# A change to a kernel

A Trainium2 kernel in raw Bass. Each change is traced through the code before it is run; then its result is given, and at the end why.

## The inputs

From the reference program:

~~~python
kernel_name = 'mk_xattn_seq_d4_seqx_r8_43d06f'
~~~

The reference program's inputs, by name, type and shape:

~~~text
x: float32 [32, 64, 256]
ctx_2048: float32 [32, 64, 256]
mask_Bx1xSxS2_ff0: float32 [32, 1, 64, 64]
mask_1x1xSxS2_fc1: float32 [1, 1, 64, 64]
mask_Bx1xSxS2_ff1: float32 [32, 1, 64, 64]
L0_xattn_ln1_scale: float32 [256]
L0_xattn_ln1_offset: float32 [256]
L0_xattn_wq1: float32 [256, 2048]
L0_xattn_bq1: float32 [2048]
L0_xattn_wk1: float32 [256, 2048]
L0_xattn_bk1: float32 [2048]
L0_xattn_wv1: float32 [256, 2048]
L0_xattn_bv1: float32 [2048]
L0_xattn_wo1: float32 [2048, 256]
L0_xattn_bo1: float32 [256]
L0_xattn_bias_k1: float32 [1, 1, 16, 128]
L0_xattn_bias_v1: float32 [1, 1, 16, 128]
L0_xattn_ln2_scale: float32 [256]
L0_xattn_ln2_offset: float32 [256]
L0_xattn_wq2: float32 [256, 2048]
L0_xattn_bq2: float32 [2048]
L0_xattn_wk2: float32 [256, 2048]
L0_xattn_bk2: float32 [2048]
L0_xattn_wv2: float32 [256, 2048]
L0_xattn_bv2: float32 [2048]
L0_xattn_wo2: float32 [2048, 256]
L0_xattn_bo2: float32 [256]
L0_xattn_bias_k2: float32 [1, 1, 16, 128]
L0_xattn_bias_v2: float32 [1, 1, 16, 128]
L0_xattn_ln_mlp_scale: float32 [256]
L0_xattn_ln_mlp_offset: float32 [256]
L0_xattn_w_fc1: float32 [256, 1024]
L0_xattn_b_fc1: float32 [1024]
L0_xattn_w_fc2: float32 [1024, 256]
L0_xattn_b_fc2: float32 [256]
L1_xattn_Wq: float32 [256, 256]
L1_xattn_bq: float32 [256]
L1_xattn_Wk: float32 [256, 64]
L1_xattn_bk: float32 [64]
L1_xattn_Wv: float32 [256, 64]
L1_xattn_bv: float32 [64]
L1_xattn_Wo: float32 [256, 256]
L1_xattn_bo: float32 [256]
L1_xattn_gamma: float32 [256]
L1_xattn_beta: float32 [256]
L2_xattn_Wn: float32 [64, 64]
L2_xattn_bn: float32 [64]
L2_xattn_Wm: float32 [64, 64]
L2_xattn_bm: float32 [64]
L2_xattn_Wl: float32 [64, 64]
L2_xattn_bl: float32 [64]
L2_xattn_Wo: float32 [64, 64]
L2_xattn_bo: float32 [64]
L3_xattn_ln1_s: float32 [256]
L3_xattn_ln1_b: float32 [256]
L3_xattn_w_qkv: float32 [256, 768]
L3_xattn_b_qkv: float32 [768]
L3_xattn_w_ao: float32 [256, 256]
L3_xattn_b_ao: float32 [256]
L3_xattn_ln2_s: float32 [256]
L3_xattn_ln2_b: float32 [256]
L3_xattn_w_q: float32 [256, 256]
L3_xattn_b_q: float32 [256]
L3_xattn_w_kv: float32 [256, 512]
L3_xattn_b_kv: float32 [512]
L3_xattn_w_co: float32 [256, 256]
L3_xattn_b_co: float32 [256]
L3_xattn_ln3_s: float32 [256]
L3_xattn_ln3_b: float32 [256]
L3_xattn_w1: float32 [256, 1024]
L3_xattn_b1: float32 [1024]
L3_xattn_w2: float32 [1024, 256]
L3_xattn_b2: float32 [256]
~~~

## The kernel

This version passes the check below. Parts that the changes do not touch are left out, as marked.

~~~python
from contextlib import ExitStack
import numpy as np
import concourse.bass as bass
from concourse import mybir
F32 = mybir.dt.float32
F32R = mybir.dt.float32r
ALU = mybir.AluOpType
ACT = mybir.ActivationFunctionType
AX = mybir.AxisListType.X
P = 128
BATCH, SEQ, D = 32, 64, 256
TOK = BATCH * SEQ
NT = TOK // P
GT = 4
NG = NT // GT
GN = GT * P
CH = D // P
HB = P // SEQ
CROSSED_CONTEXT = True
class Chip:
# ... lines 21 to 24 left out
        self.ident = self.sb("ident", [P, P])
# ... lines 26 to 37 left out
    def ps(self, name, shape, stack):
        return stack.enter_context(self.nc.psum_tensor(name, shape, F32))
# ... lines 40 to 56 left out
def wide_attentions(chip, buffer, gain, mlp):
    nc = chip.nc
    H, K = 16, 128
    SCALE = 1.0 / float(np.sqrt(np.float32(K)))
    I = chip.inputs
    ATT = 2
# ... lines 63 to 66 left out
    BQ, BK, KEY, BV, VALUE = range(5)
    HP = 2
    PASSES = H // HP
# ... lines 70 to 75 left out
    with ExitStack() as stack:
# ... lines 77 to 84 left out
        bias_rows, bias_cols = sb("bias_rows", [H, ATT, 5, K]), sb("bias_cols", [P, 5, ATT * H])
# ... lines 86 to 101 left out
        weight_t = [sb(f"weight_t{p}", [P, GT // 2, HB, 2, SEQ]) for p in range(HP)]
# ... lines 103 to 106 left out
        o_ps = chip.ps("l0a_o_ps", [P, GT, D], stack)
# ... lines 108 to 111 left out
        half_banks = [o_ps[:, HP * x:HP * x + HP, :].rearrange("p t n -> p (t n)") for x in range(CH)]
# ... lines 113 to 115 left out
        bias_in, raw_in = [sem(f"bias_in{a}") for a in range(ATT)], [sem(f"raw_in{p}") for p in range(HP)]
# ... lines 117 to 127 left out
        q_made, k_made, v_made, s_made, t_made, c_made, o_made = (sem(f"{x}_made") for x in "qkvstco")
# ... lines 129 to 131 left out
        c_lo, top_done, shifted, total_done, inverse_done, weight_a, added = (
            sem(x) for x in ("c_lo", "top_done", "shifted", "total_done", "inverse_done", "weight_a", "added"))
        x_dram = I["x"].rearrange("b s d -> (b s) d").rearrange("(t p) d -> p t d", p=P)
        ctx_dram = I["ctx_2048"].rearrange("b s d -> (b s) d").rearrange("(t p) d -> p t d", p=P)
        def group_rows(g):
            return slice(g * GT, (g + 1) * GT)
        def group_columns(g):
            return slice(g * GN, (g + 1) * GN)
        def slot_number(i, u):
            return i * NG + u if isinstance(i, int) else None
        def first_use(S):
            if S is None or S // NG % PASSES:
                return None
            return S // NG // PASSES * NG + S % NG
        def next_pass_in(i, u):
# ... lines 147 to 154 stand in the diff
            slots(0, 0, True, False)
            for u in range(1, NG + 1):
                slots(0, u, True, True)
            with engine.Fori(1, PASSES - 1) as i:
                for u in range(1, NG + 1):
                    slots(i, u, True, True)
            for i in (PASSES - 1, PASSES):
                for u in range(1, NG + 1):
                    slots(i, u, True, True)
            with engine.Fori(PASSES + 1, LAST) as i:
# ... lines 165 to 168 left out
        with nc.Block() as block:
            @block.sync
            def _(sp):
                def fetch_w(a, cols, p):
                    for x, name in enumerate(("wq", "wk")):
                        sp.dma_start(raw[p][:, x, :, :], wt[a][name].rearrange("(c p) n -> p c n", p=P)[:, :, cols]).then_inc(raw_in[p], 16)
# ... lines 175 to 178 left out
                def fetch_biases(a):
                    for i, name in ((BQ, "bq"), (BK, "bk"), (BV, "bv")):
                        sp.dma_start(bias_rows[:, a, i, :], wt[a][name].rearrange("(h k) -> h k", k=K)).then_inc(bias_in[a], 16)
                    for i, name in ((KEY, "bias_k"), (VALUE, "bias_v")):
                        sp.dma_start(bias_rows[:, a, i, :], wt[a][name].rearrange("a b h k -> (a b h) k")).then_inc(bias_in[a], 16)
# ... lines 184 to 316 left out
            def _(pe):
# ... lines 318 to 334 left out
                def slots(i, u, this, prev, a=0):
# ... lines 336 to 341 left out
                    def project(x, p):
                        out, made = ((q_ps, q_made), (kt_ps, k_made))[x]
                        src = ((chip.h_hi, chip.h_lo), (chip.ctx_hi, chip.ctx_lo))[x]
# ... lines 345 to 360 left out
                    def attend(p):
# ... lines 362 to 407 left out
                    if this:
# ... lines 409 to 412 left out
                    if prev:
                        pe.wait_ge(weight_a, n)
                        if this:
                            pe.wait_ge(k_done, heads_before(1))
                        for x in range(HT // 2):
                            last = pe.transpose(kt_ps[:, x * P:(x + 1) * P], weight[:, 2 * x:2 * x + 2, :]
                                                .rearrange("p t k -> p (t k)"), chip.ident[:])
                        last.then_inc(t_made, 1)
                        if ending is not None:
                            pe.wait_ge(learned_done, n)
                            pe.transpose(s_banks[0][:, 0:P], learned_weight[:, group_rows(ending), :]
                                         .rearrange("p t w -> p (t w)"), chip.ident[:]).then_inc(learned_turned, 1)
                    if this:
# ... lines 426 to 430 left out
                    if prev:
                        if S in (1, 2):
                            pe.wait_ge(ctx_lo_done, {1: 7, 2: 8}[S])
                        if not this:
                            pe.wait_ge(v_done, heads_before(0))
                        pe.wait_ge(t_done, heads_before(-1))
                        attend(0)
                        pe.wait_ge(t_done, heads_before(0))
                        if this:
                            pe.wait_ge(q_done, heads_before(2))
                        attend(1)
                    if this:
# ... lines 443 to 449 stand in the diff
                        if S in VALUES:
                            pe.wait_ge(kept, GT * (VALUES[S] + 1))
                        if S == 3:
                            pe.wait_ge(cols_done, 2)
                        if ending is not None:
                            pe.wait_ge(learned_taken, endings(i, u))
                        for t in range(GT):
                            tok = slice(t * P, (t + 1) * P)
                            for x in range(HP):
                                if t == 0:
                                    pe.wait_ge(c_hi, heads_before(x - 1))
                                    pe.wait_ge(c_lo, heads_before(x - 1))
                                last = product(pe, o_ps[:, t, :], c[x][0][:, tok], c[x][1][:, tok],
                                               wo[0][:, x, :], wo[1][:, x, :], start=x == 0, stop=x == HP - 1 and ending is None)
# ... lines 464 to 470 stand in the diff
                            pe.wait_ge(shifted, n)
                        for p in range(HP):
                            for t in range(GT):
                                for b in range(HB):
                                    at = (t * HB + b) * SEQ
# ... lines 476 to 487 stand in the diff
                pe.wait_ge(ident_set, 2)
                pe.wait_ge(rows_in[0], 16)
                for ch in range(CH):
# ... lines 491 to 498 left out
            def _(act):
                def split_w(i, p):
                    act.wait_ge(raw_in[p], i * 32 + 32)
                    act.activation(w[p][0][:].rearrange("p x c k -> p (x c k)"),
                                   raw[p][:].rearrange("p x c k -> p (x c k)"), ACT.Copy).then_inc(w_hi_done, 1)
                def split_wv(i):
                    act.wait_ge(raw_v_in, i * 16 + 16)
                    act.activation(wv[0][:], raw_v[:], ACT.Copy).then_inc(wv_hi_done, 1)
                def take_context(g, ch):
                    act.wait_ge(ctx_turned, CH * g + ch + 1)
                    act.activation(chip.ctx_hi[:, ch, group_columns(g)], ctx_banks[CH * g + ch], ACT.Copy).then_inc(ctx_hi_done, 1)
# ... lines 510 to 517 left out
                def slots(i, u, this, prev, a=0):
# ... lines 519 to 557 left out
                    if prev:
                        act.wait_ge(t_made, n)
                        for p in range(HP):
                            for b in range(2):
                                half = slice(b * SEQ, (b + 1) * SEQ)
# ... lines 563 to 603 left out
            def _(dve):
# ... lines 605 to 634 left out
                def take_whole(m, ch, bank):
# ... lines 636 to 639 left out
                    dve.tensor_scalar(whole[:, ch, :], bank[:], gain[:, norm, 0, ch:ch + 1], gain[:, norm, 1, ch:ch + 1],
                                      ALU.mult, ALU.add).then_inc(x_whole_done, 1)
# ... lines 642 to 645 left out
                def spread_values(a):
# ... lines 647 to 651 left out
                    heads = slice(a * H, (a + 1) * H)
                    for r in range(0, P, VW):
                        dve.tensor_copy(spread_v[:, :, r], bias_cols[:, BV, heads])
                        diag = flat[:, r + 1:r + 1 + (P + 1) * (H - 1) + 1:P + 1]
                        last = dve.tensor_tensor(diag, bias_cols[:, VALUE, heads], bias_cols[:, BV, heads], ALU.subtract)
                    last.then_inc(spread_done, 1)
                def keep_values(a):
                    dve.wait_ge(values_done, a + 1)
                    dve.wait_ge(bo_in, 16 * ATT * (P // VW))
                    for t in range(GT):
                        r = slice(VW * t, VW * (t + 1))
                        dve.tensor_tensor(value_rows[r, t, :], o_ps[r, 0, :], bo_rows[r, a, :], ALU.add).then_inc(kept, 1)
# ... lines 664 to 673 stand in the diff
                        dve.wait_ge(s_made, n)
                        dve.tensor_reduce(top[:].rearrange("p (h t) -> p h t", h=HP), scored, AX, ALU.max).then_inc(top_done, 1)
                        dve.wait_ge(top_done, n)
                        if S != 1:
                            dve.wait_ge(exp_done, n - 1)
                        dve.tensor_tensor(by_head(logit[:]), scored, top[:].rearrange("p (h t a) -> p h t a", h=HP, a=1)
                                          .to_broadcast([P, HP, GT, SEQ + 1]), ALU.subtract).then_inc(shifted, 1)
                    if S == 1:
                        rest_of_context(2, 1)
                    if prev:
                        dve.wait_ge(exp_done, n)
                        dve.tensor_reduce(total[:], expd[:], AX, ALU.add).then_inc(total_done, 1)
                        dve.wait_ge(total_done, n)
                        dve.reciprocal(inverse[:], total[:]).then_inc(inverse_done, 1)
                        dve.wait_ge(inverse_done, n)
                        dve.tensor_tensor(weight[:], expd[:, :, 0:SEQ], inverse[:].rearrange("p (t a) -> p t a", a=1)
                                          .to_broadcast([P, HT, SEQ]), ALU.mult).then_inc(weight_a, 1)
                        column = i % PASSES * HP + 1 if isinstance(i, int) else i * HP + (1 - a * H)
# ... lines 692 to 699 stand in the diff
                        for ch in range(CH):
                            take_whole(TURNS[S], ch, half_banks[ch])
                    if S == 3:
                        take_biases(1)
                    if S is not None and S + 1 in TURNS:
# ... lines 705 to 707 left out
                        else:
                            dve.wait_ge(added, outputs_before(S))
# ... lines 710 to 712 left out
                    if prev:
# ... lines 714 to 716 left out
                    if next_pass_in(i, u):
                        split_wv(i + 1)
                    if S in SPREAD:
# ... lines 720 to 727 stand in the diff
                normalise(0)
                rest_of_context(0, 1)
                dve.wait_ge(gain_in[0], 32)
                for n, ch in enumerate((1, 0)):
# ... lines 732 to 734 left out
                    dve.tensor_scalar(whole[:, ch, :], first_banks[ch], gain[:, 0, 0, ch:ch + 1], gain[:, 0, 1, ch:ch + 1],
                                      ALU.mult, ALU.add).then_inc(x_whole_done, 1)
# ... lines 737 to 751 left out
def dense_mlp(chip, tag, function, prepared, out=None, turn=None, entry=None, late=None):
# ... lines 753 to 755 left out
    with ExitStack() as stack:
# ... lines 757 to 760 left out
        if entry is not None:
# ... lines 762 to 766 left out
            QUARTER = 2
            quarters = []
            for start in range(0, FC, QUARTER):
                cols, own = slice(start * P, (start + QUARTER) * P), slice(start, start + QUARTER)
# ... lines 771 to 800 left out
        hooks = turn(stack) if turn else {}
# ... lines 802 to 805 left out
        def group_rows(g):
            return slice(g * GT, (g + 1) * GT)
        with nc.Block() as block:
            @block.gpsimd
            def _(pool):
# ... lines 811 to 823 left out
                def rest_of_entry(n):
                    for c in range(CH):
                        pool.wait_ge(x_whole_done, CH * n + c + 1)
                        own = group_columns(n + 1)
# ... lines 828 to 950 left out
            def _(act):
# ... lines 952 to 960 left out
                def chunk(g, f):
# ... lines 962 to 970 left out
                    act.activation(hidden_hi[f % 2][:], hidden[f % 2][:], ACT.Copy).then_inc(hi_done, 1)
                def high_weights(f):
                    for m in range(len(quarters)):
                        if BEHIND[m] == f:
                            act.activation(quarters[m][1], quarters[m][0], ACT.Copy).then_inc(w_hi_done, 1)
# ... lines 976 to 988 left out
                if turn:
                    for g in range(1, NG):
                        for f in range(FC):
                            chunk(g, f)
                            if ENTRY.get(g) == f - 1:
# ... lines 994 to 1001 stand in the diff
                        for f in range(FC):
                            chunk(g, f)
            @block.vector
            def _(dve):
# ... lines 1006 to 1027 left out
                def take_whole(n):
                    for c in range(CH):
# ... lines 1030 to 1032 left out
                        dve.tensor_scalar(whole[:, c, :], turn_ps[:, c, :], entry[:, 0, c:c + 1], entry[:, 1, c:c + 1],
                                          ALU.mult, ALU.add).then_inc(x_whole_done, 1)
                def lows(g, done=None):
                    for f in range(LEAD, FC):
# ... lines 1037 to 1041 left out
                        if entry is not None and isinstance(g, int) and g == 0 and f in (2, 3):
                            measure_group(f - 1)
                        if late is not None and isinstance(g, int) and g == 0 and f == LATE + 1:
                            for c in range(CH):
# ... lines 1046 to 1053 stand in the diff
                            rest_of_turned(done)
                def output(g):
                    dve.wait_ge(b2_added, g + 1)
                    for t in range(GT):
                        if t < GT - 1:
                            dve.wait_ge(tile_made, g * (GT - 1) + t + 1)
                        else:
                            dve.wait_ge(used, g * FC + FC)
                        row = tile_of(chip.x, g * GT + t)
                        dve.tensor_tensor(row, out_ps[:, t, 0:D], row, ALU.add).then_inc(tile_free, 1)
                def between(g):
                    low(g + 1, 0)
                    output(g)
# ... lines 1067 to 1081 left out
                if turn:
# ... lines 1083 to 1096 left out
def mlp_weights(chip, tag, w1, b1, w2, b2, norm, keep):
# ... lines 1098 to 1118 left out
    def beside(found):
# ... lines 1120 to 1136 left out
        def scalar(act, k):
            i = piece_of(k)
            if i is not None:
                c, cols = pieces[i]
                if i == 0:
                    for free, count in found["place_free"]:
                        act.wait_ge(free, count)
                act.wait_ge(w1_in, 16 * (i + 1))
                act.activation(w1_hi[:, c, cols], raw1[:], ACT.Copy).then_inc(w1_hi_done, 1)
            for n, after in enumerate(AFTER):
                if k == after:
                    if n == 0:
                        act.wait_ge(w2_in, 16)
                        for free, count in found["context_free"]:
                            act.wait_ge(free, count)
                    own = slice(n * quarter, (n + 1) * quarter)
                    act.activation(w2_hi[:, own, :], raw2[:, own, :], ACT.Copy).then_inc(w2_hi_done, 1)
        def gpsimd(pool, k):
            for n, after in enumerate(AFTER):
                if k == after + 1:
                    own = slice(n * quarter, (n + 1) * quarter)
# ... lines 1158 to 1170 left out
def narrow_attention(chip, tag, heads, kv_heads, phases, score_scale, multiply, tensors, beside=None, place=None, ending=None):
    nc = chip.nc
    following = beside is not None
    HD = D // heads
    GROUPS = heads // kv_heads
    HALF = 64
    QB = D // P
    QS = 2 * QB
    PER = HALF // HD
    VC = kv_heads * HD
    KB = max(1, VC // P)
    CHUNK = 16
# ... lines 1183 to 1187 left out
    LAG = 3
    VR = 6
    BQ, BK, BV = 0, QB, QB + KB
    NV = BV + CH
# ... lines 1192 to 1205 left out
    def by_set(t):
        return t.rearrange("p (k s f) -> p s k f", s=QS, f=HD)
    def ordered(t):
        return t.rearrange("p (s k f) -> p s k f", s=QS, f=HD)
# ... lines 1210 to 1238 left out
    with ExitStack() as keep:
# ... lines 1240 to 1249 left out
        score = [given.take([P, CHUNK, SEQ]) if given and b < 2 else sb(f"score{b}", [P, CHUNK, SEQ]) for b in range(LAG)]
        top = [sb(f"top{b}", [P, CHUNK]) for b in range(LAG)]
        weight_t = sb("weight_t", [P, CHUNK // 2, P])
# ... lines 1253 to 1262 left out
        q_made, k_made, q_taken, k_taken, parts_act, parts_dve, value_made, value_taken, bo_added = (
            sem(s) for s in ("q_made", "k_made", "q_taken", "k_taken", "parts_act", "parts_dve", "value_made", "value_taken", "bo_added"))
# ... lines 1265 to 1267 left out
        turned_taken = [sem(f"turned_taken{i}") for i in range(2)]
# ... lines 1269 to 1273 left out
        ln_measured, ln_gathered, ln_spread_done, ln_inverse_done, ln_away_done, normed_done, normed_turned, h_hi_done, h_lo_done = (
            sem(s) for s in ("ln_measured", "ln_gathered", "ln_spread_done", "ln_inverse_done", "ln_away_done", "normed_done", "normed_turned",
                             "h_hi_done", "h_lo_done"))
# ... lines 1277 to 1293 left out
        with nc.Block() as block:
# ... lines 1295 to 1368 left out
            def _(pe):
# ... lines 1370 to 1388 left out
                def scores(s):
                    T = s // CT
# ... lines 1391 to 1429 left out
                def attend(c):
                    T = c // CT
# ... lines 1432 to 1455 left out
                def output(T):
                    wo = phases[T // NT]["w"]["o"]
                    pe.wait_ge(o_lo_done, T + 1)
                    for c in range(CH):
                        last = product(pe, out_ps[:, 1, :], o_t[0][:, c, :], o_t[1][:, c, :], wo[0][:, c, :], wo[1][:, c, :],
                                       start=c == 0, stop=c == CH - 1)
                    last.then_inc(out_made, 1)
# ... lines 1463 to 1590 left out
            def _(dve):
# ... lines 1592 to 1626 left out
                def add_output(T):
                    t = T % NT
                    dve.wait_ge(bo_added, T + 1)
                    dve.wait_ge(out_made, T + 1)
                    dve.tensor_tensor(chip.x[:, t, :], out_ps[:, 1, :], chip.x[:, t, :], ALU.add).then_inc(out_added, 1)
                    dve.wait_ge(out_added, T + 1)
                    measure(chip, dve, t).then_inc(ln_measured, 1)
# ... lines 1634 to 1664 left out
                for m in FIRST_DVE:
                    dve.wait_ge(k_taken, m // PER + 1)
                    out, in_, own = part(m, 0, kc)
                    dve.tensor_scalar(out, in_, own, None, ALU.mult).then_inc(parts_dve, 1)
                for s in range(SLOTS):
                    done, job, added = ended_tile(s), job_of(s), added_tile(s)
# ... lines 1671 to 1698 left out
def phase_weights(chip, tag, ph, stack, heads, kv_heads, head_mask, vb):
    HD = D // heads
    GROUPS = heads // kv_heads
    HALF = 64
    QS, QB = 2 * D // P, D // P
    VC = kv_heads * HD
    BQ, BK, BV = 0, QB, QB + 1
    NV = BV + CH
# ... lines 1707 to 1712 left out
    def by_set(t):
        return t.rearrange("p (k s f) -> p s k f", s=QS, f=HD)
    def ordered(t):
        return t.rearrange("p (s k f) -> p s k f", s=QS, f=HD)
    raw_q, raw_k, raw_v, raw_o = sbp("raw_q", [P, CH, D]), sbp("raw_k", [P, CH, VC]), sbp("raw_v", [P, CH, VC]), sbp("raw_o", [P, CH, D])
    set_q, set_k = sbp("set_q", [P, CH, D]), sbp("set_k", [P, CH, P])
    bias_in_rows, bias_rows = sbp("bias_in_rows", [1, D + 2 * VC]), sbp("bias_rows", [1, NV, P])
    bv_wide = sbp("bv_wide", [P, CH, P])
    head_pick, side_mask = sbp("head_pick", [P, 2, HALF // HD]), sbp("side_mask", [P, kv_heads])
    raw_in, mask_in, bias_in, bo_in, bias_spread, bias_turned, bias_ready, ordered_done, w_hi_done, w_lo_done, bv_spread, bv_used, bo_ready = (
        sem(s) for s in ("raw_in", "mask_in", "bias_in", "bo_in", "bias_spread", "bias_turned", "bias_ready",
                         "ordered_done", "w_hi_done", "w_lo_done", "bv_spread", "bv_used", "bo_ready"))
    bias_cols, bo_row = ph["bias_cols"], ph["bo_row"]
    splits = [(ph["w"][k], src) for k, src in (("v", raw_v), ("o", raw_o), ("q", set_q), ("k", set_k))]
    def sync(sp):
        for t, k in ((raw_q, "q"), (raw_k, "k"), (raw_v, "v"), (raw_o, "o")):
            sp.dma_start(t[:], chunked(ph[k][0])).then_inc(raw_in, 16)
        for start, n, k in ((0, D, "q"), (D, VC, "k"), (D + VC, VC, "v")):
            sp.dma_start(bias_in_rows[0:1, start:start + n], ph[k][1].rearrange("(a n) -> a n", a=1)).then_inc(bias_in, 16)
        sp.dma_start(ph["masks"][:], ph["mask"].rearrange("b a q k -> (b a q) k")
                     .rearrange("(t p) k -> p t k", p=P)).then_inc(mask_in, 16)
        sp.dma_start(bo_row[:], ph["o"][1].rearrange("(a n) -> a n", a=1).to_broadcast([P, D])).then_inc(bo_in, 16)
        sp.wait_ge(mask_in, 16)
# ... lines 1736 to 1763 stand in the diff
            dve.wait_ge(w_hi_done, i + 1)
            dve.tensor_tensor(w_[1][:], src[:], w_[0][:].bitcast(F32), ALU.subtract).then_inc(w_lo_done, 1)
    def tensor_bias(pe, cols_ps):
        pe.wait_ge(bias_spread, 1)
        for i in range(NV):
            last = pe.matmul(cols_ps[:, i:i + 1], bias_rows[0:1, i, :], chip.one[0:1, 0:1], start=True, stop=True)
        last.then_inc(bias_turned, 1)
    def vector_bias(dve, cols_ps):
        dve.wait_ge(bias_turned, 1)
        dve.tensor_copy(bias_cols[:], cols_ps[:, 0:NV]).then_inc(bias_ready, 1)
        dve.wait_ge(bias_ready, 1)
        dve.tensor_copy(bv_wide[:], bias_cols[:, BV:NV].rearrange("p (c a) -> p c a", a=1)
                        .to_broadcast([P, CH, P])).then_inc(bv_spread, 1)
# ... lines 1777 to 1781 left out
    def vector_output(dve, row_ps):
        dve.wait_ge(bv_used, 1)
        dve.wait_ge(bo_in, 16)
        dve.tensor_tensor(bo_row[:], row_ps[:, 0:D], bo_row[:], ALU.add).then_inc(bo_ready, 1)
    return dict(sync=sync, gpsimd=gpsimd, vector_order=vector_order, scalar=scalar, vector_split=vector_split,
                tensor_bias=tensor_bias, vector_bias=vector_bias, tensor_output=tensor_output, vector_output=vector_output)
def narrow_tensors(chip, tag, heads, kv_heads, phases, multiply, keep, place):
    HD = D // heads
    VC = kv_heads * HD
    KB = max(1, VC // P)
    VR = 6
    NV = D // P + KB + CH
# ... lines 1794 to 1812 left out
def ready_masks(chip, pool, tag, heads, kv_heads, head_pick, side_mask, head_mask, vb):
    HD = D // heads
# ... lines 1815 to 1825 left out
    side = side_mask[:].rearrange("p (m j) -> p m j", j=2)
# ... lines 1827 to 1845 left out
def last_raws(chip, tag, phases, room):
    def sem(name):
        return chip.sem(f"{tag}_{name}")
    QB = D // P
    PHS = range(len(phases))
    raw = [{k: room.take([P, CH, D]) for k in "qkvo"} for i in PHS]
    gain = [room.take([P, 2, CH]) for i in PHS]
    raw_in, gain_in, cols_in, offsets_made, bias_done = (sem(s) for s in ("raw_in", "gain_in", "cols_in", "offsets_made", "bias_done"))
# ... lines 1854 to 1884 left out
def last_weights(chip, tag, phases, score_scale, tensors, small, found, room):
    def sem(name):
        return chip.sem(f"{tag}_{name}")
    QB = D // P
    BV, NV = 2 * QB, 2 * QB + CH
    PHS = range(len(phases))
# ... lines 1891 to 1896 left out
    splits = [(i, k) for i in PHS for k in "kqvo"]
# ... lines 1898 to 1908 left out
    def scalar(act, s):
        if s == NT:
            for i, ph in enumerate(phases):
                for c in range(CH):
                    last = act.activation(bv_wide[:, i, c, :], chip.ident[:], ACT.Identity, bias=ph["bias_cols"][:, BV + c:BV + c + 1], scale=0.0)
                last.then_inc(wide_done, 1)
        for (i, k), slot in zip(splits, HI_SLOT):
            if slot == s:
                w = phases[i]["w"][k][0]
                if k in phases[i]["normed"]:
                    for c in range(CH):
                        last = act.activation(w[:, c, :], raw[i][k][:, c, :], ACT.Copy, scale=gain[i][:, 0, c:c + 1])
                else:
                    last = act.activation(w[:], raw[i][k][:], ACT.Copy)
                last.then_inc(w_hi_done, 1)
# ... lines 1924 to 1960 left out
    I = {k[9:]: v for k, v in chip.inputs.items() if k.startswith("L2_xattn_")}
# ... lines 1962 to 1986 left out
    I = {k[9:]: v for k, v in chip.inputs.items() if k.startswith("L0_xattn_")}
# ... lines 1988 to 2001 left out
    I = {k[9:]: v for k, v in chip.inputs.items() if k.startswith("L1_xattn_")}
# ... lines 2003 to 2014 left out
    I = {k[9:]: v for k, v in chip.inputs.items() if k.startswith("L3_xattn_")}
# ... lines 2016 to 2049 left out
def layer2(chip, last, given):
# ... lines 2051 to 2053 left out
    with ExitStack() as stack:
# ... lines 2055 to 2062 left out
        ln_rows = [sb(f"ln_rows{b}", [P, D]) for b in range(2)]
        measured, ln_gathered, ln_spread_done, ln_inverse_done, ln_away_done, ln_rows_done, ln_turned, h_hi_done, h_lo_done = (
# ... lines 2065 to 2068 left out
        def done_tile(n, later):
            return n - 3 - later if 0 <= n - 3 - later < NT else None
        normed = [sb(f"normed{b}", [P, 2, D]) for b in range(2)]
        maps = [sb(f"maps{b}", [P, 2, D]) for b in range(2)]
        value_t = [sb(f"value_t{b}", [P, CH, P]) for b in range(2)]
        top, total, inv = sb("top", [P, NB]), sb("total", [P, NB]), sb("inv", [P, NB])
        expd, weight = sb("expd", [P, NB, D]), sb("weight", [P, NB, D])
        weight_t = sb("weight_t", [P, HB, CH, D])
        attended = sb("attended", [P, D])
        conv_ps = chip.ps(f"{tag}_conv_ps", [P, 2, D], stack)
        value_ps = chip.ps(f"{tag}_value_ps", [P, 512], stack)
        score_ps = chip.ps(f"{tag}_score_ps", [P, HB, CH, D], stack)
        turned_ps = chip.ps(f"{tag}_turned_ps", [P, HB, CH, D], stack)
        mo_ps, out_ps = chip.ps(f"{tag}_mo_ps", [P, 512], stack), chip.ps(f"{tag}_out_ps", [P, 512], stack)
        normed_done, conv_made, value_made, maps_done, value_done, score_made, top_done, exp_done, inv_done, weight_a, weight_b = (
            sem(s) for s in ("normed_done", "conv_made", "value_made", "maps_done", "value_done", "score_made",
                             "top_done", "exp_done", "inv_done", "weight_a", "weight_b"))
        turned_taken = [sem(f"turned_taken{b}") for b in range(HB)]
        context_done = sem("context_done")
        turned, mo_made, mo_done, out_made, out_done = (
# ... lines 2089 to 2092 left out
        with nc.Block() as block:
# ... lines 2094 to 2097 left out
            def _(pe):
                def slot(n, j, conv, soft, attend, out):
                    u, v = j % 2, (j - 1) % 2
                    if soft:
                        pe.wait_ge(maps_done, n)
                        for b in range(HB):
                            if attend:
                                pe.wait_ge(exp_done, HB * (n - 2) + b + 1)
                            half = slice(b * SEQ, (b + 1) * SEQ)
                            for t in range(CH):
                                final = pe.matmul(score_ps[:, b, t, :], maps[v][half, 0, t * P:(t + 1) * P], maps[v][half, 1, :],
                                                 start=True, stop=True)
                            final.then_inc(score_made, 1)
# ... lines 2111 to 2115 left out
                    last["tensor"](pe, n, mo_ps)
                    if attend:
                        for b in range(HB):
                            pe.wait_ge((weight_a, weight_b)[b], n - 1)
                            for t in range(CH):
                                for c in range(CH):
                                    final = pe.transpose(turned_ps[:, b, c, t * P:(t + 1) * P],
                                                        weight[:, b * CH + t, c * P:(c + 1) * P], chip.ident[:])
                            final.then_inc(turned, 1)
                    if conv:
                        pe.wait_ge(normed_done, n + 1)
                        pe.wait_ge(context_done, n + 1)
# ... lines 2128 to 2143 stand in the diff
                            pe.wait_ge(h_lo_done, t)
                        if conv:
                            pe.wait_ge(value_done, n)
                        pe.wait_ge(ln_rows_done, t + 1)
                        for c in range(CH):
                            turn = pe.transpose(value_ps[:, D + c * P:D + (c + 1) * P], ln_rows[t % 2][:, c * P:(c + 1) * P], chip.ident[:])
                        turn.then_inc(ln_turned, 1)
                    if conv:
                        if soft:
                            pe.wait_ge(value_done, n)
                        for c in range(CH):
# ... lines 2155 to 2160 stand in the diff
                pe.wait_ge(w_ready, 1)
                tiles(slot)
            @block.gpsimd
            def _(pool):
                def spread_of_tile(t):
                    own = slice(t, t + 1)
                    pool.wait_ge(ln_gathered, t + 1)
                    pool.tensor_scalar(ln_spread[:, own], chip.x_moments[:, own, 1], 1e-5, None, ALU.add).then_inc(ln_spread_done, 1)
                    pool.wait_ge(ln_spread_done, 2 * t + 1)
                    pool.tensor_tensor(ln_inverse[:, own], ln_spread[:, own], chip.minus_half[:], ALU.pow).then_inc(ln_inverse_done, 1)
                    pool.wait_ge(ln_inverse_done, t + 1)
                    pool.tensor_tensor(ln_spread[:, own], chip.x_moments[:, own, 0], ln_inverse[:, own], ALU.mult).then_inc(ln_spread_done, 1)
                    pool.wait_ge(ln_spread_done, 2 * t + 2)
                    pool.tensor_scalar(ln_away[:, own], ln_spread[:, own], -1.0, None, ALU.mult).then_inc(ln_away_done, 1)
                def slot(n, j, conv, soft, attend, out):
                    if done_tile(n, 1) is not None:
                        spread_of_tile(done_tile(n, 1))
# ... lines 2178 to 2187 left out
            def _(act):
                def slot(n, j, conv, soft, attend, out):
                    u, v = j % 2, (j - 1) % 2
                    t = done_tile(n, 2)
                    if t is not None:
                        act.wait_ge(ln_away_done, t + 1)
                        if t > 1:
                            act.wait_ge(ln_turned, t - 1)
                        act.activation(ln_rows[t % 2][:], chip.x[:, t, :], ACT.Identity, bias=ln_away[:, t:t + 1],
                                       scale=ln_inverse[:, t:t + 1]).then_inc(ln_rows_done, 1)
                    if attend:
                        act.wait_ge(turned, HB * (n - 2) + 1)
                        act.activation(weight_t[:, 0, :, :].rearrange("p c t -> p (c t)"),
                                       turned_ps[:, 0, :, :].rearrange("p c t -> p (c t)"), ACT.Copy).then_inc(turned_taken[0], 1)
                    if soft:
                        for b in range(HB):
                            act.wait_ge(top_done, HB * (n - 1) + b + 1)
                            if attend:
                                act.wait_ge((weight_a, weight_b)[b], n - 1)
                            for i in range(b * CH, (b + 1) * CH):
# ... lines 2208 to 2219 stand in the diff
                            made = act.activation(weight[:, i, :], expd[:, i, :], ACT.Copy, scale=inv[:, i:i + 1])
                        made.then_inc(weight_b, 1)
                    if t is not None:
                        act.wait_ge(ln_turned, t + 1)
                        act.activation(columns_of(chip.h_hi, t), value_ps[:, D:2 * D].rearrange("p (c n) -> p c n", c=CH),
                                       ACT.Copy).then_inc(h_hi_done, 1)
# ... lines 2226 to 2228 left out
            def _(dve):
# ... lines 2230 to 2232 left out
                def slot(n, j, conv, soft, attend, out):
                    if conv:
                        if attend:
                            dve.wait_ge(value_made, n - 1)
                        prepare(n, j % 2)
                    t = done_tile(n, 1)
# ... lines 2239 to 2246 left out
                    t = done_tile(n, 3)
                    if t is not None:
                        dve.wait_ge(h_hi_done, t + 1)
                        dve.tensor_tensor(columns_of(chip.h_lo, t), value_ps[:, D:2 * D].rearrange("p (c n) -> p c n", c=CH),
                                          columns_of(chip.h_hi, t).bitcast(F32), ALU.subtract).then_inc(h_lo_done, 1)
                    last["vector"](dve, n, mo_ps)
# ... lines 2253 to 2262 left out
                    if conv:
                        dve.wait_ge(conv_made, n + 1)
                        for i in range(2):
                            final = dve.tensor_scalar(maps[j % 2][:, i, :], conv_ps[:, i, :], bias[:, i:i + 1], None, ALU.add)
                        final.then_inc(maps_done, 1)
                    if soft:
# ... lines 2269 to 2271 left out
                        for i in range(NB // 2):
                            final = dve.tensor_scalar(weight[:, i, :], expd[:, i, :], inv[:, i:i + 1], None, ALU.mult)
# ... lines 2274 to 2288 left out
        chip = Chip(nc, inputs, stack)
# ... lines 2290 to 2304 left out
~~~

## The check

Each version is built for the chip and then run in the instruction-level simulator with its race detector on. The run must end, and the outputs must be finite and agree with the reference within bounds. A version can fail by a data race, a semaphore race, a deadlock, NaN or inf, wrong values, a read of memory that it has not written, or a refusal by the build. The simulator fills memory that was never written with NaN and refuses most reads of bytes that still belong to an earlier tile.

## Change 1, to the kernel above

~~~diff
--- before.py
+++ after.py
@@ -147,8 +147,6 @@
             return u == NG - 1 and not (isinstance(i, int) and i == LAST)
         def ending_group(i, u):
             return u - 1 if isinstance(i, int) and i in (PASSES - 1, LAST) else None
-        def last_scores(S):
-            return S == ATT * PASSES * NG - 1
         def endings(i, u):
             return i // PASSES * NG + u
         def passes(engine, slots):
@@ -443,7 +441,7 @@
                         if S == 0:
                             pe.wait_ge(k_done, 1)
                         project(1, 1)
-                    def output():
+                    if prev:
                         pe.wait_ge(wo_split, i + 1)
                         if S in TURNS:
                             pe.wait_ge(x_whole_done, CH * (TURNS[S] + 1))
@@ -464,7 +462,7 @@
                             if ending is not None:
                                 last = pe.matmul(o_ps[:, t, :], weights_t[:], value_rows[:, t, :], start=False, stop=True)
                         last.then_inc(o_made, 1)
-                    def score():
+                    if this:
                         pe.wait_ge(q_done, heads_before(2))
                         pe.wait_ge(k_done, heads_before(2))
                         if prev:
@@ -476,12 +474,6 @@
                                     last = pe.matmul(s_ps[b * SEQ:(b + 1) * SEQ, p, t * (SEQ + 1):(t + 1) * (SEQ + 1)],
                                                      q[p][:, at:at + SEQ], k[p][:, t // 2 * 4 + b * 2 + t % 2, :], start=True, stop=True)
                         last.then_inc(s_made, 1)
-                    if prev and not last_scores(S):
-                        output()
-                    if this:
-                        score()
-                    if prev and last_scores(S):
-                        output()
                     if S == 0:
                         pe.wait_ge(ctx_lo_done, 5)
                         turn_context(2, 1)
@@ -664,10 +656,6 @@
                 def slots(i, u, this, prev, a=0):
                     n = i * NG + u
                     S = slot_number(i, u)
-                    def add_output(u, n):
-                        own = group_rows(u - 1)
-                        dve.wait_ge(o_made, n)
-                        dve.tensor_tensor(chip.x[:, own, :], o_ps[:], chip.x[:, own, :], ALU.add).then_inc(added, 1)
                     def by_head(t):
                         return t.rearrange("p (h t) k -> p h t k", h=HP)
                     if prev:
@@ -692,8 +680,6 @@
                         dve.tensor_tensor(learned_weight[:, group_rows(u - 1), bass.ds(column, HP)],
                                           expd[:, :, SEQ:SEQ + 1].rearrange("p (h t) a -> p t (h a)", h=HP),
                                           inverse[:].rearrange("p (h t) -> p t h", h=HP), ALU.mult).then_inc(learned_done, 1)
-                    if S is not None and S > 0 and last_scores(S - 1):
-                        add_output(u - 1, n - 1)
                     if S in (0, 1, 2):
                         rest_of_context(*((2, 0), (3, 0), (3, 1))[S])
                     if S in TURNS:
@@ -720,8 +706,10 @@
                         spread_values(SPREAD[S])
                     if S is not None and 1 <= S < 1 + NG:
                         measure_context(S - 1)
-                    if prev and not last_scores(S):
-                        add_output(u, n)
+                    if prev:
+                        own = group_rows(u - 1)
+                        dve.wait_ge(o_made, n)
+                        dve.tensor_tensor(chip.x[:, own, :], o_ps[:], chip.x[:, own, :], ALU.add).then_inc(added, 1)
                 dve.wait_ge(x_in[0], 16)
                 measure_group(0)
                 rest_of_context(0, 0)
@@ -994,8 +982,8 @@
                                 take_entry(g)
                             if f == 6:
                                 take_turned(g - 1)
-                            if g == 1 and f in (3, 7):
-                                hooks["scalar"](act, (f - 3) // 4)
+                            if g == 1 and f == 2:
+                                hooks["scalar"](act)
                     take_turned(NG - 1)
                 else:
                     with act.Fori(1, NG) as g:
@@ -1046,8 +1034,8 @@
                                 dve.wait_ge(late_hi, c + 1)
                                 dve.tensor_scalar(late_whole[:, c, :], late_ps[:, c, :], late[:, 0, c:c + 1], late[:, 1, c:c + 1],
                                                   ALU.mult, ALU.add).then_inc(late_whole_done, 1)
-                        if turn and g == 1 and f in range(2, 6):
-                            hooks["vector_order"](dve, f - 2)
+                        if turn and g == 1 and f == 2:
+                            hooks["vector_order"](dve)
                         if turn and g == 2 and f == 3:
                             hooks["vector_split"](dve)
                         if turn and done is not None and f == 6:
@@ -1736,28 +1724,24 @@
         sp.wait_ge(bo_in, 16)
     def gpsimd(pool):
         ready_masks(chip, pool, tag, heads, kv_heads, head_pick, side_mask, head_mask, vb)
-    def vector_order(dve, step):
-        if step == 0:
-            dve.wait_ge(raw_in, 64)
-            dve.wait_ge(bias_in, 48)
-        if step < CH:
-            dve.tensor_copy(ordered(set_q[:, step, :]), by_set(raw_q[:, step, :]))
-        if step == 2:
-            dve.tensor_copy(ordered(bias_rows[:, BQ:BK, :].rearrange("p c f -> p (c f)")), by_set(bias_in_rows[:, 0:D]))
-        if step == 3:
-            for side in range(2):
-                half = slice(side * HALF, (side + 1) * HALF)
-                dve.tensor_copy(bias_rows[:, BK, half], bias_in_rows[:, D:D + VC])
-                last = dve.tensor_copy(set_k[:, :, half], raw_k[:])
-            last.then_inc(ordered_done, 1)
-            dve.tensor_copy(bias_rows[:, BV:NV, :].rearrange("p c (k g f) -> p (c k) g f", g=GROUPS, f=HD),
-                            bias_in_rows[:, D + VC:D + 2 * VC].rearrange("p (k a f) -> p k a f", a=1, f=HD)
-                            .to_broadcast([1, kv_heads, GROUPS, HD])).then_inc(bias_spread, 1)
-    def scalar(act, step):
+    def vector_order(dve):
+        dve.wait_ge(raw_in, 64)
+        dve.wait_ge(bias_in, 48)
+        for c in range(CH):
+            dve.tensor_copy(ordered(set_q[:, c, :]), by_set(raw_q[:, c, :]))
+        dve.tensor_copy(ordered(bias_rows[:, BQ:BK, :].rearrange("p c f -> p (c f)")), by_set(bias_in_rows[:, 0:D]))
+        for side in range(2):
+            half = slice(side * HALF, (side + 1) * HALF)
+            dve.tensor_copy(bias_rows[:, BK, half], bias_in_rows[:, D:D + VC])
+            last = dve.tensor_copy(set_k[:, :, half], raw_k[:])
+        last.then_inc(ordered_done, 1)
+        dve.tensor_copy(bias_rows[:, BV:NV, :].rearrange("p c (k g f) -> p (c k) g f", g=GROUPS, f=HD),
+                        bias_in_rows[:, D + VC:D + 2 * VC].rearrange("p (k a f) -> p k a f", a=1, f=HD)
+                        .to_broadcast([1, kv_heads, GROUPS, HD])).then_inc(bias_spread, 1)
+    def scalar(act):
         act.wait_ge(raw_in, 64)
-        if step == 1:
-            act.wait_ge(ordered_done, 1)
-        for w_, src in splits[2 * step:2 * step + 2]:
+        act.wait_ge(ordered_done, 1)
+        for w_, src in splits:
             act.activation(w_[0][:], src[:], ACT.Copy).then_inc(w_hi_done, 1)
     def vector_split(dve):
         for i, (w_, src) in enumerate(splits):
@@ -2128,16 +2112,6 @@
                         for i in range(2):
                             final = pe.matmul(conv_ps[:, i, :], w_cols[:, i, :], normed[u][:, i, :], start=True, stop=True)
                         final.then_inc(conv_made, 1)
-                    if attend:
-                        pe.wait_ge(value_done, n - 1)
-                        for b in range(HB):
-                            pe.wait_ge(turned_taken[b], n - 1)
-                        for c in range(CH):
-                            for b in range(HB):
-                                half = slice(b * SEQ, (b + 1) * SEQ)
-                                final = pe.matmul(mo_ps[half, 0:D], value_t[u][:, c, half], weight_t[:, b, c, :],
-                                                 start=c == 0, stop=c == CH - 1)
-                        final.then_inc(mo_made, 1)
                     t = done_tile(n, 2)
                     if t is not None:
                         if t > 0:
@@ -2155,6 +2129,16 @@
                             value = pe.matmul(value_ps[:, c * P:(c + 1) * P], context[:, n, c * P:(c + 1) * P], w_cols[:, 2, :],
                                              start=True, stop=True)
                         value.then_inc(value_made, 1)
+                    if attend:
+                        pe.wait_ge(value_done, n - 1)
+                        for b in range(HB):
+                            pe.wait_ge(turned_taken[b], n - 1)
+                        for c in range(CH):
+                            for b in range(HB):
+                                half = slice(b * SEQ, (b + 1) * SEQ)
+                                final = pe.matmul(mo_ps[half, 0:D], value_t[u][:, c, half], weight_t[:, b, c, :],
+                                                 start=c == 0, stop=c == CH - 1)
+                        final.then_inc(mo_made, 1)
                 for i in range(4):
                     final = pe.transpose(value_ps[:, i * P:(i + 1) * P], w_rows[:, i, :], chip.ident[:])
                 final.then_inc(w_turned, 1)
@@ -2208,12 +2192,12 @@
                                 final = act.activation(expd[:, i, :], score_ps[:, b, i % CH, :], ACT.Exp,
                                                       bias=top[:, i:i + 1], accum_out=total[:, i:i + 1])
                             final.then_inc(exp_done, 1)
+                    if conv:
+                        act.wait_ge(value_made, n + 1)
+                        act.activation(value_t[u][:].rearrange("p c n -> p (c n)"), value_ps[:, 0:D], ACT.Copy).then_inc(value_done, 1)
                     if attend:
                         act.wait_ge(mo_made, n - 1)
                         act.activation(attended[:], mo_ps[:, 0:D], ACT.Identity, bias=bias[:, 2:3]).then_inc(mo_done, 1)
-                    if conv:
-                        act.wait_ge(value_made, n + 1)
-                        act.activation(value_t[u][:].rearrange("p c n -> p (c n)"), value_ps[:, 0:D], ACT.Copy).then_inc(value_done, 1)
                     if soft:
                         act.wait_ge(inv_done, HB * n)
                         for i in range(NB // 2, NB):
~~~

### Trace

1. The diff, hunk by hunk.
 - `last_scores` is deleted.
 - On the wide PE, `output()` and `score()` become inline blocks in fixed order (o_ps, s_ps, o_made, s_made).
 - On the wide DVE, `add_output` is inlined at the slot's end (o_ps, chip.x, added).
 - In the mlp, the ACT hook runs once at g == 1, f == 2, and the DVE hook once at g == 1, f == 2.
 - In `phase_weights`, `vector_order` and `scalar` lose their `step` argument (set_q, set_k, bias_rows, ordered_done, bias_spread, w_hi_done).
 - In layer2 on PE, the `attend` product (value_t, weight_t, mo_ps, mo_made) moves behind the layer-norm transposes and the value product.
 - In layer2 on ACT, the copy into `value_t[u]` (value_made, value_done) moves ahead of the read of `mo_ps` (mo_made, mo_done).

2. Wide PE order. ATT * PASSES * NG = 2 * 8 * 4 = 64, so `last_scores` held only for S == 63. For S = 0 only the score ran, and it still does. For S = 1 to 62 the order was output then score, as now. At S = 63 the score came first and now follows the output. Can that cycle? The output at 63 waits on `c_hi`, `c_lo` and similar counts made from slot 62's scores, and on `wo_split`. DVE takes those scores after `s_made >= n`, already raised by the previous slot's score block. Slot 63's own score is needed only by slot 64's softmax. No cycle appears in the printed lines.

3. Wide DVE add. For S = 63 the old form deferred the add to slot 64 with arguments `u - 1, n - 1`. The new form waits for `o_made >= n` at the end of slot 63. PE raises that count in its slot 63 without needing DVE's slot 64, so the wait is met. Rows are `group_rows(u - 1)` in both forms. The o_ps overwrite in slot 64 depends on `c_lo` waits, whose increments are in lines left out; the add itself now comes earlier, not later. That leaves no finding here.

4. Weight hooks. ACT issues chunk(1, 2), then waits `raw_in >= 64` and `ordered_done >= 1`. Does DVE reach `ordered_done` without a later ACT chunk? DVE calls `vector_order` in the iteration f == 2 of g == 1. What that iteration consumes before the hook is in lines left out, but a low part of chunk 2 needs only chunk 2's high part, which ACT issued before the wait. Both raw waits come from the DMA queue. The bodies of all four steps are present: two set_q copies for c = 0, 1, the BQ bias, two sides of BK and set_k, then the spread. The splits loop covers v, o, q, k in order, so `w_hi_done` still reaches 4 and `vector_split` at g == 2 finds i + 1 for each i. `ordered_done` is incremented by the last set_k copy, behind the set_q copies on the same DVE queue, as before. The printed functions and calls agree in their argument lists.

5. Layer2 slots by number. In slot n with `u = j % 2`, conv makes the value of tile n, soft handles tile n - 1, and attend handles tile n - 2. `value_t` has two buffers. Tile 0 is written in slot 0 into buffer 0, tile 1 into buffer 1. In slot 2, u = 0: attend reads `value_t[0]` holding tile 0, and conv writes `value_t[0]` with tile 2. The same buffer serves both, so the write must follow the read.

6. The old closing line. PE issued the attend product and `final.then_inc(mo_made, 1)` first. ACT ran `act.wait_ge(mo_made, n - 1)` before the value copy: at n = 2 it waited for mo_made 1, which is tile 0's product. Only then did it write `value_t[0]`. PE order before `value_made` gave a second ordering.

7. The new order at n = 2. PE executes the value matmuls into `value_ps[:, 0:D]` and raises `value_made` to 3. After that it waits `value_done >= 1` and `turned_taken[b] >= 1`, then issues four matmuls per the c and b loops with lhsT `value_t[0][:, c, half]`. ACT, after its exponentials, runs `act.wait_ge(value_made, 3)` and at once copies `value_ps` into `value_t[0][:]`. Its `mo_made >= 1` wait now stands behind this copy.

8. Could another line hold ACT's copy back? The earlier waits of the ACT slot are `ln_away_done`, `ln_turned >= t - 1`, `turned`, `top_done` and `weight_a`/`weight_b`. None is raised by slot 2's mo product; `turned` comes from transposes issued before it, and `top_done` follows scores issued before it. Could PE's waits make its read come earlier? `value_done >= 1` was met in slot 0 by tile 0's copy, and it does not bound tile 2's copy from below. `turned_taken[0]` is raised by ACT before its copy, and `turned_taken[1]` has no printed tie that would put the copy after the matmuls. The read at the PE and the write at ACT are therefore unordered in both directions.

9. Middle and last trips. At a middle n = 9 with u = 1, the product of tile 7 reads `value_t[1]` while ACT, released by `value_made >= 10`, writes tile 9 there. The last conv slot, tile 15, does the same against tile 13. In the slots without conv there is no copy, so those two are safe. Every conv slot with attend is exposed. The Trainium skill (architecture page) says engines run in parallel and synchronise only through semaphores, so nothing else separates ACT from PE.

10. Is a deadlock met instead? The value product waits for `value_done >= n`, raised in ACT's slot n - 1, for `ln_rows_done`, which ACT raises at its slot start, and for `h_lo_done`, which DVE raises. ACT's `value_made >= n + 1` wait needs only PE work placed before the attend block. Then `mo_made >= n - 1` follows, and PE's attend waits are all already raised by ACT or DVE work without dependence on `mo_done` in the printed lines. The slot completes.

11. A second, smaller place: `value_done` used to imply that the previous `mo_ps` read was over, because ACT read `mo_ps` first. It no longer does. Whether a `mo_done` wait covers `last["tensor"](pe, n, mo_ps)` is in lines left out, so nothing is built on it.

12. Weighing. The wide-attention and weight-hook changes close. The layer2 change leaves `value_t[u]` read by PE for tile n - 2 and written by ACT for tile n with no ordering edge, from slot 2 onward. Wrong values may also follow, since the overwrite can land before the read, but a detector for unordered accesses reports the pair first. The forecast is a data race on `value_t[0]` in the first slot that has both conv and attend.

Verdict before the run: it fails with a data race (chance of passing: 3 in 100).

### Result

The version failed with a data race.

~~~text
RaceCondition: Single-core race (core 0)
WRITE(l2_value_t0) without proper synchronization with prior op READ(l2_value_t0) which is PE instruction #8466, but this WRITE is only synchronized with PE instructions through #8465.
Prior Instruction I-9295 :  PE Matmult wait:S[l2_turned_taken1]>=1 out=[dt.float32@l2_mo_ps_set:[[512, 64], [1, 256]]] in=[dt.float32@l2_weight_t_set:[[1024, 128], [1, 256]], dt.float32@l2_value_t0_set:[[256, 128], [1, 64]]] start_tensor_calc=True stop_tensor_calc=False tile_size=(128, 64) tile_position=(0, 0) 
Current Instruction I-10076 : ACT Activation wait:S[l2_value_made]>=3 out=[dt.float32@l2_value_t0_set:[[256, 128], [1, 256]]] in=[dt.float32@l2_value_ps_set:[[512, 128], [1, 256]], 0, 1, 0] func=ActivationFunctionType.Copy  update:S[l2_value_done]++1
~~~

## Trying a fix

Steps 7 and 8 found this: the `l2_value_made` >= 3 wait covers PE through #8465, while #8466, the product behind `l2_turned_taken1` >= 1, still reads `l2_value_t0`. The copy needs a `mo_made` wait; adding it there keeps both new orders.

~~~diff
--- before.py
+++ after.py
@@ -2195,4 +2195,6 @@
                     if conv:
                         act.wait_ge(value_made, n + 1)
+                        if attend:
+                            act.wait_ge(mo_made, n - 1)
                         act.activation(value_t[u][:].rearrange("p c n -> p (c n)"), value_ps[:, 0:D], ACT.Copy).then_inc(value_done, 1)
                     if attend:
~~~

`mo_made` >= n - 1 is raised by the last matmul that reads `value_t[u]`, so the copy follows the whole product. PE waits there only for `value_done` >= n - 1 and `turned_taken`, never for this slot's copy, so no cycle shows. The remaining risk is a left-out user of `mo_ps` that relied on its read coming before `value_done`; the printed `weight_b` wait already orders the next product behind that read. Chance of passing: 90 in 100.

The patched version passed the check.

The patched version passed, which confirms that the missing `mo_made` wait was the fault and that no cycle arises in the simulator; it was not run on a chip. The patch cures the fault. Both new orders stay, but the copy into `value_t[u]` can no longer overlap the product that reads it. The feared left-out user of `mo_ps` did not show. No run tested the other hunks alone.

## Why change 1 failed

The deciding rule, from the message and the code, is that a buffer's rewriter on another engine must be ordered, by its own wait or by a chain of waits, behind an increment on the buffer's last read, on a later compute instruction of the reading engine, or on or behind an explicit drain of it that follows the read. Before the change two things gave that order: PE issued the product ahead of the increment of `value_made`, and ACT's `mo_made` wait stood ahead of the copy.

A chip can be harmed. The architecture page of the Trainium skill says engines synchronise only through semaphores, and PE may be held at `turned_taken[1]`, whose increment is in lines left out, while ACT overwrites the older tile. The wrong product itself was not run.

The trace in hindsight. The forecast was right. Steps 6 to 8 decided it: they found both old orderings gone and no other wait holding ACT back. Step 4 leaned on left-out lines for what DVE consumes before the hook, and step 3 on unseen `c_lo` increments. The patched version keeps those wide-attention and weight-hook changes, so the check settles them together for the simulator. Step 11's doubt about `mo_ps` is settled there too: the patched version still copies into `value_t[u]` before ACT reads `mo_ps`, and it passed.

To carry over. When a consumer block moves behind the producer that releases a double buffer's rewriter, or the rewriter moves ahead of its wait on the consumer, check by slot number that the rewriter's remaining waits still cover the last read of the buffer.
